# Two residual graph-convolution blocks with layer norms, using Strassen-Winograd products

A Trainium2 kernel in Tile, and a series of changes to it. Each change is traced through the code, then its result is given.

The kernel handles 128 graphs of 128 nodes and 512 features in 32 groups of four, and iteration `t` of its main loop interleaves the first two layers of group `t` with the last two layers of group `t - 1`. Each product with a 512 by 512 weight is a seven-multiplication Winograd scheme: `data_blocks` and `weight_blocks` form the operand sums, `wino_a` and `wino_b` accumulate in PSUM banks, and Scalar and Vector move the results to SBUF. The sync queue loads `XT`, `AR`, `AT` and `X`, and `degrees` sends reciprocal degrees through DRAM to broadcast them into `R`, from which `normalized` makes `AH`. `layernorm` takes statistics on Vector, forms the reciprocal deviation on GpSimd with `OP.pow`, and applies both on Vector. Tracked dependences between tiles order the engines, pools rotate the slots of each tag, and `pinned` keeps chosen instructions in program order.

## The reference

~~~python
import numpy as np
import jax
import jax.numpy as jnp
def _softmax(x, axis=-1):
    return jax.nn.softmax(x, axis=axis)
def _gelu(x):
    return jax.nn.gelu(x, approximate=True)
def _silu(x):
    return jax.nn.silu(x)
def _sigmoid(x):
    return jax.nn.sigmoid(x)
def _layernorm(x, axis=-1, eps=1e-5):
    m = jnp.mean(x, axis=axis, keepdims=True)
    v = jnp.var(x, axis=axis, keepdims=True)
    return (x - m) / jnp.sqrt(v + eps)
def _scatter_add(tgt, idx, src, axis=0):
    return tgt.at[idx].add(src)
def _segment_sum(src, seg, n):
    return jax.ops.segment_sum(src, seg, n)
kernel_name = 'mk_adj_resnorm_d2_adj_512_2768ad'
def setup_inputs(seed: int = 0):
    np.random.seed(seed)
    _w = jnp.asarray
    def _rec_inputs():
        import jax
        import jax.numpy as jnp
        _gk = jax.random.key(seed)
        x = -0.0003929 + 0.9999 * jax.random.normal(jax.random.fold_in(_gk, 1), (128, 128, 512), jnp.float32)
        _a = jax.random.bernoulli(jax.random.fold_in(_gk, 2), 0.0625, (128, 128, 128))
        _a = jnp.logical_or(_a, jnp.swapaxes(_a, -1, -2))
        _a = jnp.logical_or(_a, jnp.eye(128, dtype=bool))
        _af = _a.astype(jnp.float32)
        _af = _af * jax.random.uniform(jax.random.fold_in(_gk, 3), (128, 128, 128), jnp.float32, 0.05, 1)
        adj = _af
        return x, adj
    x, adj = _rec_inputs()
    def _L0_gnn_setup():
        import jax, jax.numpy as jnp
        import numpy as np
        EPS = 1e-06
        key = jax.random.key(seed)
        k1, k2, k3 = jax.random.split(key, 3)
        B, N, F, O = (8, 4096, 512, 512)
        x = jax.random.normal(k1, (B, N, F), dtype=jnp.float32)
        adj = jax.random.uniform(k2, (B, N, N), dtype=jnp.float32)
        W = jax.random.normal(k3, (O, 2 * F), dtype=jnp.float32) * (1.0 / np.sqrt(2 * F))
        return {'x': x, 'adj': adj, 'W': W}
    _L0_gnn_all = _L0_gnn_setup()
    _L0_gnn_in = {k: v for k, v in _L0_gnn_all.items() if k in ('W', )}
    del _L0_gnn_all
    def _L1_gnn_setup():
        import jax, jax.numpy as jnp
        import numpy as np
        B, N, F_IN, F_HID, F_OUT = (32, 1024, 512, 512, 512)
        def _gcn_layer(x, adj, W, b):
            support = jnp.einsum('bnf,fh->bnh', x, W)
            return jnp.einsum('bnm,bmh->bnh', adj, support) + b
        key = jax.random.key(seed)
        ks = jax.random.split(key, 8)
        def xavier(k, fan_in, fan_out):
            bound = float(np.sqrt(6.0 / (fan_in + fan_out)))
            return jax.random.uniform(k, (fan_in, fan_out), jnp.float32, -bound, bound)
        return {'batch_graph': jax.random.normal(ks[0], (B, N, F_IN), jnp.float32), 'adj': jax.random.uniform(ks[1], (B, N, N), jnp.float32), 'W1': xavier(ks[2], F_IN, F_HID), 'b1': jnp.zeros((F_HID,), jnp.float32), 'W2': xavier(ks[3], F_HID, F_HID), 'b2': jnp.zeros((F_HID,), jnp.float32), 'W3': xavier(ks[4], F_HID, F_OUT), 'b3': jnp.zeros((F_OUT,), jnp.float32)}
    _L1_gnn_all = _L1_gnn_setup()
    _L1_gnn_in = {k: v for k, v in _L1_gnn_all.items() if k in ('W1', 'b1', 'W2', 'b2', 'W3', 'b3', )}
    del _L1_gnn_all
    return {
        "x": x,
        "adj": adj,
        "L0_gnn_W": _L0_gnn_in["W"],
        "L1_gnn_W1": _L1_gnn_in["W1"],
        "L1_gnn_b1": _L1_gnn_in["b1"],
        "L1_gnn_W2": _L1_gnn_in["W2"],
        "L1_gnn_b2": _L1_gnn_in["b2"],
        "L1_gnn_W3": _L1_gnn_in["W3"],
        "L1_gnn_b3": _L1_gnn_in["b3"],
    }
def reference(x, adj, L0_gnn_W, L1_gnn_W1, L1_gnn_b1, L1_gnn_W2, L1_gnn_b2, L1_gnn_W3, L1_gnn_b3):
    import jax
    import jax.numpy as jnp
    def _L0_gnn_ref(x, adj, W):
        import jax, jax.numpy as jnp
        import numpy as np
        EPS = 1e-06
        deg = jnp.sum(adj, axis=-1, keepdims=True)
        agg = jnp.einsum('bij,bjf->bif', adj, x) / jnp.maximum(deg, EPS)
        cat = jnp.concatenate([x, agg], axis=2)
        out = jnp.einsum('bnf,of->bno', cat, W)
        return jax.nn.relu(out)
    def _L1_gnn_ref(batch_graph, adj, W1, b1, W2, b2, W3, b3):
        import jax, jax.numpy as jnp
        import numpy as np
        B, N, F_IN, F_HID, F_OUT = (32, 1024, 512, 512, 512)
        def _gcn_layer(x, adj, W, b):
            support = jnp.einsum('bnf,fh->bnh', x, W)
            return jnp.einsum('bnm,bmh->bnh', adj, support) + b
        x = jax.nn.relu(_gcn_layer(batch_graph, adj, W1, b1))
        x = jax.nn.relu(_gcn_layer(x, adj, W2, b2))
        out = _gcn_layer(x, adj, W3, b3)
        return out
    x = _layernorm(x + _L0_gnn_ref(x, adj, L0_gnn_W), axis=-1)
    x = _layernorm(x + _L1_gnn_ref(x, adj, L1_gnn_W1, L1_gnn_b1, L1_gnn_W2, L1_gnn_b2, L1_gnn_W3, L1_gnn_b3), axis=-1)
    return x
~~~

## The kernel

This version passes the check below.

~~~python
from contextlib import ExitStack
import concourse.bass as bass
import concourse.tile as tile
from concourse import mybir
from concourse._compat import with_exitstack
F32 = mybir.dt.float32
AF = mybir.ActivationFunctionType
OP = mybir.AluOpType
AX = mybir.AxisListType
P = 128
G = 4
DEG_EPS = 1e-6
LN_EPS = 1e-5
@with_exitstack
def gnn_resnorm_kernel(
    ctx: ExitStack,
    tc: tile.TileContext,
    x: bass.AP,
    xT: bass.AP,
    adj: bass.AP,
    adjT: bass.AP,
    w0T: bass.AP,
    w1: bass.AP,
    b1: bass.AP,
    w2: bass.AP,
    b2: bass.AP,
    w3: bass.AP,
    b3: bass.AP,
    out: bass.AP,
):
    nc = tc.nc
    NG, _, _, F = x.shape
    C = F // P
    H = F // 2
    assert F == 512 and x.shape[1] == P and x.shape[2] == G
    consts = ctx.enter_context(tc.tile_pool(name="consts", bufs=1))
    loads = ctx.enter_context(tc.tile_pool(name="loads", bufs=2))
    work = ctx.enter_context(tc.tile_pool(name="work", bufs=1))
    small = ctx.enter_context(tc.tile_pool(name="small", bufs=4))
    dram = ctx.enter_context(tc.tile_pool(name="dram", bufs=4, space=bass.MemoryType.DRAM))
    psum = ctx.enter_context(tc.tile_pool(name="psum", bufs=8, space=bass.MemoryType.PSUM))
    X, XT, AT, AR, AH, R = {}, {}, {}, {}, {}, {}
    XA, Y, U, G1, GA, H1, HA, S2, H2, KA, S3, OUT = ({} for _ in range(12))
    CHAIN = {}
    def pinned(ins):
        return tc.keep_in_program_order(ins)
    def add(dst, a, b, op=OP.add, engine=None):
        return (engine or nc.vector).tensor_tensor(dst, a, b, op=op)
    def weight(w, name):
        t = consts.tile([P, C, F], F32, tag=name, name=name)
        nc.sync.dma_start(t, w.rearrange("(c p) o -> p c o", p=P))
        return t
    def weight_blocks(w, name):
        b00, b01 = w[:, 0:2, 0:H], w[:, 0:2, H:F]
        b10, b11 = w[:, 2:4, 0:H], w[:, 2:4, H:F]
        t = consts.tile([P, 3, 2, H], F32, tag=f"{name}_t", name=f"{name}_t")
        t2, t3, t4 = (t[:, i] for i in range(3))
        add(t3, b11, b01, OP.subtract)
        add(b01, b01, b00, OP.subtract)
        add(t2, b11, b01, OP.subtract)
        add(t4, b10, t2, OP.subtract)
        return {1: b00, 2: b10, 3: b11, 4: t4, 5: b01, 6: t2, 7: t3}
    def data_blocks(t, name, pin=False):
        a00, a01 = t[:, 0:2, 0:2, :], t[:, 2:4, 0:2, :]
        a10, a11 = t[:, 0:2, 2:4, :], t[:, 2:4, 2:4, :]
        s = work.tile([P, 3, 2, 2, P], F32, tag="xs" if pin else "as", name=f"{name}_s", bufs=1 if pin else 2)
        s1, s2, s4 = (s[:, i] for i in range(3))
        for dst, a, b, op in (
            (s1, a10, a11, OP.add),
            (s2, s1, a00, OP.subtract),
            (a10, a00, a10, OP.subtract),
            (s4, a01, s2, OP.subtract),
        ):
            ins = add(dst, a, b, op, nc.gpsimd)
            if pin:
                pinned(ins)
        return {1: a00, 2: a01, 3: s4, 4: a11, 5: s1, 6: s2, 7: a10}
    def bias_cols(b, name):
        t = consts.tile([P, C], F32, tag=name, name=name)
        nc.sync.dma_start(t, b.rearrange("(c p) -> p c", p=P))
        return t
    def load(q):
        XT[q] = loads.tile([P, C, G, P], F32, tag="xT", name=f"xT_{q}")
        pinned(nc.sync.dma_start(XT[q], xT[q]))
        AR[q] = loads.tile([P, G, P], F32, tag="ar", name=f"ar_{q}")
        pinned(nc.sync.dma_start(AR[q], adj[q]))
        AT[q] = loads.tile([P, G, P], F32, tag="at", name=f"at_{q}", bufs=3)
        pinned(nc.sync.dma_start(AT[q], adjT[q]))
    def load_rows(q):
        X[q] = loads.tile([P, G, F], F32, tag="x", name=f"x_{q}", bufs=1)
        pinned(nc.sync.dma_start(X[q], x[q]))
    def degrees(q):
        d = small.tile([P, G], F32, tag="deg", name=f"deg_{q}")
        pinned(nc.vector.tensor_reduce(d, AR[q], axis=AX.X, op=OP.add))
        pinned(nc.vector.tensor_scalar(d, d, DEG_EPS, None, op0=OP.max))
        pinned(nc.vector.reciprocal(d, d))
        dd = dram.tile([G, P], F32, tag="dd", name=f"dd_{q}")
        pinned(nc.sync.dma_start(dd.rearrange("g i -> i g"), d))
        R[q] = loads.tile([P, G, P], F32, tag="r", name=f"r_{q}", bufs=1)
        pinned(
            nc.sync.dma_start(
                R[q], bass.AP(tensor=dd.tensor, offset=dd.offset, ap=[[0, P], [P, G], [1, P]])
            )
        )
    def normalized(q):
        AH[q] = loads.tile([P, G, P], F32, tag="ah", name=f"ah_{q}")
        pinned(nc.vector.tensor_tensor(AH[q], AT[q], R[q], op=OP.mult))
    neg_half = consts.tile([P, 2], F32, tag="neg_half", name="neg_half")
    nc.vector.memset(neg_half, -0.5)
    wb_raw = weight(w0T[F : 2 * F], "wb")
    load(0)
    wa_raw = weight(w0T[0:F], "wa")
    wb_sb = weight_blocks(wb_raw, "wb")
    XA[0] = data_blocks(XT[0], "x_0", pin=True)
    wa_sb = weight_blocks(wa_raw, "wa")
    degrees(0)
    load_rows(0)
    w1_raw = weight(w1, "w1")
    b1_sb = bias_cols(b1, "b1")
    w2_raw = weight(w2, "w2")
    b2_sb = bias_cols(b2, "b2")
    w3_raw = weight(w3, "w3")
    b3_sb = consts.tile([P, F], F32, tag="b3", name="b3")
    nc.sync.dma_start(b3_sb, bass.AP(tensor=b3.tensor, offset=b3.offset, ap=[[0, P], [1, F]]))
    normalized(0)
    w1_sb = weight_blocks(w1_raw, "w1")
    w2_sb = weight_blocks(w2_raw, "w2")
    w3_sb = weight_blocks(w3_raw, "w3")
    def bank(name):
        return psum.tile([P, 2, H], F32, tag="ps", name=name)
    def copied(p, name):
        t = work.tile([P, 2, H], F32, tag="s", name=name, bufs=6)
        nc.scalar.copy(t, p)
        return t
    def product(p, a, b, k, start, transposed):
        for o in range(2):
            for c in range(2):
                if transposed:
                    lhsT, rhs = b[k][:, c, o * P : (o + 1) * P], a[k][:, c].rearrange("p g n -> p (g n)")
                else:
                    lhsT, rhs = a[k][:, c, o, :], b[k][:, c, :]
                nc.tensor.matmul(
                    p[:, o, :], lhsT, rhs, start=start and o == 0 and c == 0, stop=c == 1, skip_group_check=True
                )
    def aggregate(p, q, m, n):
        for j in range(2):
            g = 2 * m + j
            nc.tensor.matmul(
                p[:, j, :], AH[q][:, g, :], Y[q][:, g, n * H : (n + 1) * H],
                start=False, stop=True, skip_group_check=True,
            )
    def wino_a(key, a, b, c00, c11, transposed=False, inner=None):
        py, pz, px = bank(f"{key}_y"), bank(f"{key}_z"), bank(f"{key}_x")
        product(py, a, b, 1, True, transposed)
        s1 = copied(py, f"{key}_s1")
        product(pz, a, b, 5, True, transposed)
        product(py, a, b, 6, False, transposed)
        s2 = copied(py, f"{key}_s2")
        product(px, a, b, 2, True, transposed)
        if inner is not None:
            add(s2, s2, pz)
            inner(px, 0, 0)
        c00(s1, px)
        product(py, a, b, 7, False, transposed)
        s3 = copied(py, f"{key}_s3")
        if inner is None:
            c11(s3, pz)
        CHAIN[key] = py, pz, s2, s3
    def wino_b(key, a, b, c10, c01, c11=None, transposed=False, inner=None):
        py, pz, s2, s3 = CHAIN.pop(key)
        if inner is not None:
            inner(pz, 1, 1)
            c11(s3, pz)
        product(py, a, b, 4, False, transposed)
        if inner is not None:
            inner(py, 1, 0)
        c10(py)
        if inner is not None:
            pv = bank(f"{key}_v")
            product(pv, a, b, 3, True, transposed)
            inner(pv, 0, 1)
            c01(s2, pv)
        else:
            product(pz, a, b, 3, False, transposed)
            c01(s2, pz)
    def rows(t, m, n):
        return t[:, 2 * m : 2 * m + 2, n * H : (n + 1) * H]
    def cols(t, m, n):
        return t[:, 2 * n : 2 * n + 2, 2 * m : 2 * m + 2, :]
    def sums_to(t, m, n):
        return lambda s, p: add(rows(t, m, n), p, s)
    def layernorm(t, gs, name, store=None):
        k = len(gs)
        mv = small.tile([P, k, 2], F32, tag="mv", name=f"mv_{name}")
        for i, g in enumerate(gs):
            st = small.tile([P, 6], F32, tag="st", name=f"st_{name}_{i}")
            nc.vector.bn_stats(st, t[:, g, :])
            nc.vector.bn_aggr(mv[:, i, :], st)
        rstd = small.tile([P, 2, k], F32, tag="rstd", name=f"rstd_{name}")
        nc.gpsimd.tensor_scalar(rstd[:, 0, :], mv[:, :, 1], LN_EPS, None, op0=OP.add)
        nc.gpsimd.tensor_tensor(rstd[:, 1, :], rstd[:, 0, :], neg_half[:, 0:k], op=OP.pow)
        for i, g in enumerate(gs):
            nc.vector.tensor_scalar(
                t[:, g, :], t[:, g, :], mv[:, i, 0:1], rstd[:, 1, i : i + 1], op0=OP.subtract, op1=OP.mult
            )
    def seg_y_a(q):
        Y[q] = work.tile([P, G, F], F32, tag="row", name=f"y_{q}", bufs=2)
        wino_a(f"y_{q}", XA[q], wb_sb, sums_to(Y[q], 0, 0), sums_to(Y[q], 1, 1))
    def seg_y_b(q):
        wino_b(
            f"y_{q}", XA[q], wb_sb, lambda p: nc.scalar.copy(rows(Y[q], 1, 0), p), sums_to(Y[q], 0, 1)
        )
    def residual(q, m, n):
        def f(s, p):
            u = rows(U[q], m, n)
            add(u, p, s)
            nc.vector.scalar_tensor_tensor(u, u, 0.0, rows(X[q], m, n), op0=OP.max, op1=OP.add)
        return f
    def seg_l0_a(q):
        U[q] = work.tile([P, G, F], F32, tag="u", name=f"u_{q}", bufs=2)
        wino_a(
            f"l0_{q}", XA[q], wa_sb, residual(q, 0, 0), None,
            inner=lambda p, m, n: aggregate(p, q, m, n),
        )
    def seg_l0_b(q):
        wino_b(
            f"l0_{q}", XA[q], wa_sb,
            lambda p: nc.vector.scalar_tensor_tensor(
                rows(U[q], 1, 0), p, 0.0, rows(X[q], 1, 0), op0=OP.max, op1=OP.add
            ),
            residual(q, 0, 1),
            residual(q, 1, 1),
            inner=lambda p, m, n: aggregate(p, q, m, n),
        )
        for m in range(2):
            layernorm(U[q], (2 * m, 2 * m + 1), f"0_{q}_{m}")
    def seg_g1(q, gs):
        if gs[0] == 0:
            G1[q] = work.tile([P, C, G, P], F32, tag="T", name=f"g1_{q}", bufs=2)
        for g in gs:
            p = bank(f"g1_{q}_{g}").rearrange("p a (b n) -> p (a b) n", n=P)
            for c in range(C):
                nc.tensor.matmul(p[:, c, :], U[q][:, g, c * P : (c + 1) * P], AT[q][:, g, :], start=True, stop=True)
            nc.scalar.copy(G1[q][:, :, g, :], p)
        if gs[-1] == G - 1:
            GA[q] = data_blocks(G1[q], f"g1_{q}")
    def with_b3(q):
        for g in range(G):
            pinned(add(U[q][:, g, :], U[q][:, g, :], b3_sb, OP.add, nc.gpsimd))
    def relu_cols(q, c, m0, m1):
        t = H1[q][:, c, 2 * m0 : 2 * m1, :]
        nc.scalar.activation(t, t, AF.Relu, bias=b1_sb[:, c : c + 1])
    def sums_cols(q, m, n):
        def f(s, p):
            add(cols(H1[q], m, n), p.rearrange("p o (g n) -> p o g n", n=P), s.rearrange("p o (g n) -> p o g n", n=P))
            if (m, n) == (0, 0):
                relu_cols(q, 0, 0, 1)
                relu_cols(q, 1, 0, 1)
            if (m, n) == (0, 1):
                relu_cols(q, 2, 0, 2)
                relu_cols(q, 3, 0, 2)
        return f
    def seg_h1_a(q):
        H1[q] = work.tile([P, C, G, P], F32, tag="T", name=f"h1_{q}", bufs=2)
        wino_a(f"h1_{q}", GA[q], w1_sb, sums_cols(q, 0, 0), sums_cols(q, 1, 1), transposed=True)
    def seg_h1_b(q):
        def c10(p):
            for o in range(2):
                nc.scalar.activation(
                    H1[q][:, o, 2:4, :], p[:, o, :].rearrange("p (g n) -> p g n", n=P), AF.Relu, bias=b1_sb[:, o : o + 1]
                )
        wino_b(f"h1_{q}", GA[q], w1_sb, c10, sums_cols(q, 0, 1), transposed=True)
        HA[q] = data_blocks(H1[q], f"h1_{q}")
    def seg_s2_a(q):
        S2[q] = work.tile([P, G, F], F32, tag="row", name=f"s2_{q}", bufs=2)
        wino_a(f"s2_{q}", HA[q], w2_sb, sums_to(S2[q], 0, 0), sums_to(S2[q], 1, 1))
    def seg_s2_b(q):
        wino_b(
            f"s2_{q}", HA[q], w2_sb, lambda p: nc.scalar.copy(rows(S2[q], 1, 0), p), sums_to(S2[q], 0, 1)
        )
    def seg_h2(q):
        H2[q] = work.tile([P, C, G, P], F32, tag="T", name=f"h2_{q}", bufs=2)
        for o in range(C):
            p = bank(f"h2_{q}_{o}").rearrange("p a (b n) -> p (a b) n", n=P)
            for g in range(G):
                nc.tensor.matmul(p[:, g, :], S2[q][:, g, o * P : (o + 1) * P], AT[q][:, g, :], start=True, stop=True)
            nc.scalar.activation(H2[q][:, o], p, AF.Relu, bias=b2_sb[:, o : o + 1])
        KA[q] = data_blocks(H2[q], f"h2_{q}")
    def seg_s3_a(q):
        S3[q] = work.tile([P, G, F], F32, tag="row", name=f"s3_{q}", bufs=2)
        wino_a(f"s3_{q}", KA[q], w3_sb, sums_to(S3[q], 0, 0), sums_to(S3[q], 1, 1))
    def seg_s3_b(q):
        wino_b(
            f"s3_{q}", KA[q], w3_sb, lambda p: nc.scalar.copy(rows(S3[q], 1, 0), p), sums_to(S3[q], 0, 1)
        )
    def seg_last(q, gs):
        o = work.tile([P, 2, F], F32, tag="o", name=f"o_{q}_{gs[0]}", bufs=3)
        for i, g in enumerate(gs):
            p = bank(f"o_{q}_{g}").rearrange("p a n -> p (a n)")
            nc.tensor.matmul(p, AT[q][:, g, :], S3[q][:, g, :], start=True, stop=True)
            nc.vector.tensor_tensor(o[:, i, :], p, U[q][:, g, :], op=OP.add)
        layernorm(o, (0, 1), f"1_{q}_{gs[0]}")
        nc.sync.dma_start(out[q][:, gs[0] : gs[0] + 2, :], o)
    for t in range(NG + 1):
        new, old, more = t < NG, t >= 1, t + 1 < NG
        if more:
            load(t + 1)
        if new:
            seg_y_a(t)
        if old:
            seg_s2_a(t - 1)
            with_b3(t - 1)
        if new:
            seg_y_b(t)
        if old:
            seg_s2_b(t - 1)
        if new:
            seg_l0_a(t)
        if old:
            seg_h2(t - 1)
        if new:
            seg_l0_b(t)
        if old:
            seg_s3_a(t - 1)
        if more:
            load_rows(t + 1)
            degrees(t + 1)
        if new:
            seg_g1(t, (0, 1))
        if old:
            seg_s3_b(t - 1)
        if new:
            seg_g1(t, (2, 3))
        if old:
            seg_last(t - 1, (0, 1))
        if new:
            seg_h1_a(t)
        if old:
            seg_last(t - 1, (2, 3))
        if more:
            XA[t + 1] = data_blocks(XT[t + 1], f"x_{t + 1}", pin=True)
            normalized(t + 1)
        if new:
            seg_h1_b(t)
def kernel(**inputs):
    import numpy as np
    import concourse.bacc as bacc
    from concourse.bass_utils import run_bass_kernel_spmd
    def host(name, axes=None):
        a = np.asarray(inputs[name])
        return np.ascontiguousarray(a if axes is None else a.transpose(axes))
    B, N, F = 128, 128, 512
    NG, C = B // G, F // P
    x = np.asarray(inputs["x"]).reshape(NG, G, N, F)
    adj = np.asarray(inputs["adj"]).reshape(NG, G, N, N)
    arrays = {
        "in_x_dram": np.ascontiguousarray(x.transpose(0, 2, 1, 3)),
        "in_xT_dram": np.ascontiguousarray(x.reshape(NG, G, N, C, P).transpose(0, 4, 3, 1, 2)),
        "in_adj_dram": np.ascontiguousarray(adj.transpose(0, 2, 1, 3)),
        "in_adjT_dram": np.ascontiguousarray(adj.transpose(0, 3, 1, 2)),
        "in_w0T_dram": host("L0_gnn_W", (1, 0)),
        "in_w1_dram": host("L1_gnn_W1"),
        "in_b1_dram": host("L1_gnn_b1"),
        "in_w2_dram": host("L1_gnn_W2"),
        "in_b2_dram": host("L1_gnn_b2"),
        "in_w3_dram": host("L1_gnn_W3"),
        "in_b3_dram": host("L1_gnn_b3"),
    }
    nc = bacc.Bacc("TRN2", target_bir_lowering=False, num_devices=1)
    args = [
        nc.dram_tensor(name, a.shape, mybir.dt.from_np(a.dtype), kind="ExternalInput").ap()
        for name, a in arrays.items()
    ]
    args.append(nc.dram_tensor("out_0_dram", (NG, N, G, F), F32, kind="ExternalOutput").ap())
    with tile.TileContext(nc) as tc:
        gnn_resnorm_kernel(tc, *args)
    r = run_bass_kernel_spmd(nc, [arrays], core_ids=[0])
    out = r.results[0]["out_0_dram"]
    return np.ascontiguousarray(out.transpose(0, 2, 1, 3)).reshape(B, N, F)
~~~

## The check

Each version is built for the chip and then run in the instruction-level simulator with its race detector on. The run must end, and the outputs must be finite and agree with the reference within bounds. A version can fail by a data race (a PSUM bank conflict among them), a semaphore race, a deadlock, NaN or inf, wrong values, a read of memory that it has not written, or a refusal by the build. The simulator fills memory that was never written with NaN and refuses most reads of bytes that still belong to an earlier tile. Tile gives a tile its slot at its first write; tiles of one tag take their slots in the order in which the code first writes them, while other ready work may be reordered; a deadlock over slots is found when the kernel is built.

## Change 1, to the kernel above

~~~diff
--- before.py
+++ after.py
@@ -103,7 +103,7 @@
             )
         )
     def normalized(q):
-        AH[q] = loads.tile([P, G, P], F32, tag="ah", name=f"ah_{q}")
+        AH[q] = loads.tile([P, G, P], F32, tag="ah", name=f"ah_{q}", bufs=1)
         pinned(nc.vector.tensor_tensor(AH[q], AT[q], R[q], op=OP.mult))
     neg_half = consts.tile([P, 2], F32, tag="neg_half", name="neg_half")
     nc.vector.memset(neg_half, -0.5)
@@ -122,7 +122,6 @@
     w3_raw = weight(w3, "w3")
     b3_sb = consts.tile([P, F], F32, tag="b3", name="b3")
     nc.sync.dma_start(b3_sb, bass.AP(tensor=b3.tensor, offset=b3.offset, ap=[[0, P], [1, F]]))
-    normalized(0)
     w1_sb = weight_blocks(w1_raw, "w1")
     w2_sb = weight_blocks(w2_raw, "w2")
     w3_sb = weight_blocks(w3_raw, "w3")
@@ -149,10 +148,12 @@
                 p[:, j, :], AH[q][:, g, :], Y[q][:, g, n * H : (n + 1) * H],
                 start=False, stop=True, skip_group_check=True,
             )
-    def wino_a(key, a, b, c00, c11, transposed=False, inner=None):
+    def wino_a(key, a, b, c00, c11, transposed=False, inner=None, after_s1=None):
         py, pz, px = bank(f"{key}_y"), bank(f"{key}_z"), bank(f"{key}_x")
         product(py, a, b, 1, True, transposed)
         s1 = copied(py, f"{key}_s1")
+        if after_s1 is not None:
+            after_s1()
         product(pz, a, b, 5, True, transposed)
         product(py, a, b, 6, False, transposed)
         s2 = copied(py, f"{key}_s2")
@@ -205,7 +206,10 @@
             )
     def seg_y_a(q):
         Y[q] = work.tile([P, G, F], F32, tag="row", name=f"y_{q}", bufs=2)
-        wino_a(f"y_{q}", XA[q], wb_sb, sums_to(Y[q], 0, 0), sums_to(Y[q], 1, 1))
+        wino_a(
+            f"y_{q}", XA[q], wb_sb, sums_to(Y[q], 0, 0), sums_to(Y[q], 1, 1),
+            after_s1=(lambda: finish_h1(q - 1)) if q >= 1 else None,
+        )
     def seg_y_b(q):
         wino_b(
             f"y_{q}", XA[q], wb_sb, lambda p: nc.scalar.copy(rows(Y[q], 1, 0), p), sums_to(Y[q], 0, 1)
@@ -249,16 +253,16 @@
             pinned(add(U[q][:, g, :], U[q][:, g, :], b3_sb, OP.add, nc.gpsimd))
     def relu_cols(q, c, m0, m1):
         t = H1[q][:, c, 2 * m0 : 2 * m1, :]
-        nc.scalar.activation(t, t, AF.Relu, bias=b1_sb[:, c : c + 1])
+        return nc.scalar.activation(t, t, AF.Relu, bias=b1_sb[:, c : c + 1])
     def sums_cols(q, m, n):
         def f(s, p):
             add(cols(H1[q], m, n), p.rearrange("p o (g n) -> p o g n", n=P), s.rearrange("p o (g n) -> p o g n", n=P))
             if (m, n) == (0, 0):
                 relu_cols(q, 0, 0, 1)
                 relu_cols(q, 1, 0, 1)
-            if (m, n) == (0, 1):
-                relu_cols(q, 2, 0, 2)
-                relu_cols(q, 3, 0, 2)
+            if (m, n) == (1, 1):
+                relu_cols(q, 2, 1, 2)
+                relu_cols(q, 3, 1, 2)
         return f
     def seg_h1_a(q):
         H1[q] = work.tile([P, C, G, P], F32, tag="T", name=f"h1_{q}", bufs=2)
@@ -270,6 +274,9 @@
                     H1[q][:, o, 2:4, :], p[:, o, :].rearrange("p (g n) -> p g n", n=P), AF.Relu, bias=b1_sb[:, o : o + 1]
                 )
         wino_b(f"h1_{q}", GA[q], w1_sb, c10, sums_cols(q, 0, 1), transposed=True)
+    def finish_h1(q):
+        pinned(relu_cols(q, 2, 0, 1))
+        pinned(relu_cols(q, 3, 0, 1))
         HA[q] = data_blocks(H1[q], f"h1_{q}")
     def seg_s2_a(q):
         S2[q] = work.tile([P, G, F], F32, tag="row", name=f"s2_{q}", bufs=2)
@@ -307,11 +314,14 @@
             load(t + 1)
         if new:
             seg_y_a(t)
+        else:
+            finish_h1(t - 1)
         if old:
             seg_s2_a(t - 1)
             with_b3(t - 1)
         if new:
             seg_y_b(t)
+            normalized(t)
         if old:
             seg_s2_b(t - 1)
         if new:
@@ -339,7 +349,6 @@
             seg_last(t - 1, (2, 3))
         if more:
             XA[t + 1] = data_blocks(XT[t + 1], f"x_{t + 1}", pin=True)
-            normalized(t + 1)
         if new:
             seg_h1_b(t)
 def kernel(**inputs):
~~~

The last `relu_cols` calls and `data_blocks` for `H1` move into `finish_h1`, run in the next iteration, while `normalized(t)` moves after `seg_y_b(t)` and `AH` gets one slot. Two things are to be checked: whether every quarter of `H1[q]` receives bias and Relu once before `data_blocks` reads it, and whether `AH`'s slot is rewritten only after the previous group's `aggregate` reads.

Quarter (m, n) of `H1[q]` is feature blocks 2n and 2n+1 of graphs 2m and 2m+1. After their sums, (0, 0) gets `relu_cols(q, 0, 0, 1)` and `relu_cols(q, 1, 0, 1)`, and (1, 1) gets `relu_cols(q, 2, 1, 2)` and `relu_cols(q, 3, 1, 2)`. `c10` writes (1, 0) with bias and `AF.Relu` fused. Quarter (0, 1) is summed in `seg_h1_b` and finished by `relu_cols(q, 2, 0, 1)` and `relu_cols(q, 3, 0, 1)` directly above `data_blocks`. Each quarter is treated once. `finish_h1(q - 1)` covers groups 0 to 30 through `after_s1` and the `else` covers group 31, always ahead of `seg_s2_a(t - 1)`.

`AH[t]` is written after `seg_y_b(t)` and read by four `aggregate` calls of two matmuls in `seg_l0_a(t)` and `seg_l0_b(t)`. Those eight reads precede `normalized(t + 1)` in code order and need nothing from it, so the single slot is released and then rewritten. `R`'s one slot is refilled by `degrees(t + 1)`, which follows `normalized(t)`, so each `AH` sees its own degrees.

Verdict: it passes the check.

Result: the version passed the check.

## Change 2, to the kernel above

~~~diff
--- before.py
+++ after.py
@@ -249,16 +249,16 @@
             pinned(add(U[q][:, g, :], U[q][:, g, :], b3_sb, OP.add, nc.gpsimd))
     def relu_cols(q, c, m0, m1):
         t = H1[q][:, c, 2 * m0 : 2 * m1, :]
-        nc.scalar.activation(t, t, AF.Relu, bias=b1_sb[:, c : c + 1])
+        return nc.scalar.activation(t, t, AF.Relu, bias=b1_sb[:, c : c + 1])
     def sums_cols(q, m, n):
         def f(s, p):
             add(cols(H1[q], m, n), p.rearrange("p o (g n) -> p o g n", n=P), s.rearrange("p o (g n) -> p o g n", n=P))
             if (m, n) == (0, 0):
                 relu_cols(q, 0, 0, 1)
                 relu_cols(q, 1, 0, 1)
-            if (m, n) == (0, 1):
-                relu_cols(q, 2, 0, 2)
-                relu_cols(q, 3, 0, 2)
+            if (m, n) == (1, 1):
+                relu_cols(q, 2, 1, 2)
+                relu_cols(q, 3, 1, 2)
         return f
     def seg_h1_a(q):
         H1[q] = work.tile([P, C, G, P], F32, tag="T", name=f"h1_{q}", bufs=2)
@@ -312,6 +312,7 @@
             with_b3(t - 1)
         if new:
             seg_y_b(t)
+            normalized(t)
         if old:
             seg_s2_b(t - 1)
         if new:
@@ -339,7 +340,6 @@
             seg_last(t - 1, (2, 3))
         if more:
             XA[t + 1] = data_blocks(XT[t + 1], f"x_{t + 1}", pin=True)
-            normalized(t + 1)
         if new:
             seg_h1_b(t)
 def kernel(**inputs):
~~~

The Relu calls on column blocks 2 and 3 of `H1` move from the `(0, 1)` quarter to the `(1, 1)` quarter with a narrower range, and `normalized(t)` moves after `seg_y_b(t)`. Two things are to be checked: whether `AH[q]` is written from `R[q]` before `aggregate` reads it, and whether every quarter of `H1[q]` receives `b1_sb` and Relu before `data_blocks` reads it.

`degrees(t)` fills `R[t]` in setup or in iteration t − 1, and `normalized(t)` now stands between `seg_y_b(t)` and `seg_l0_a(t)`, whose `aggregate` calls read `AH[t]`. Group 0 is normalized in setup and again in iteration 0. `AH[0]` then names the second tile, in the other of the tag's two slots, built from the same `AT[0]` and `R[0]`; `degrees(1)` refills `R` only later in that iteration. The first place holds.

`cols(H1[q], 0, 1)` is `H1[q][:, 2:4, 0:2, :]`, feature blocks 2 and 3 of graphs 0 and 1. `sums_cols(q, 0, 1)` writes it in `seg_h1_b`, and for (0, 1) both conditions in `f`, `(0, 0)` and `(1, 1)`, are false. The moved calls `relu_cols(q, 2, 1, 2)` and `relu_cols(q, 3, 1, 2)` touch graphs 2 and 3. `data_blocks(H1[q], f"h1_{q}")` follows at once and takes that quarter as `a01`.

`b1` is all zeros, so the lost bias costs nothing, but the negative sums survive. Half the hidden features of 64 of the 128 graphs enter `S2` without Relu, and the output departs from the reference.

Verdict: it gives wrong values.

Result: the version gave wrong values.

~~~text
output 0 (128, 128, 512): relative error 4.733e-01 (under 2e-2 is asked for); farthest at (109, 27, 385): -2.404459238052368 for 0.706807017326355
~~~

## Change 3, on top of change 1

~~~diff
--- before.py
+++ after.py
@@ -103,7 +103,7 @@
             )
         )
     def normalized(q):
-        AH[q] = loads.tile([P, G, P], F32, tag="ah", name=f"ah_{q}", bufs=1)
+        AH[q] = loads.tile([P, G, P], F32, tag="ah", name=f"ah_{q}")
         pinned(nc.vector.tensor_tensor(AH[q], AT[q], R[q], op=OP.mult))
     neg_half = consts.tile([P, 2], F32, tag="neg_half", name="neg_half")
     nc.vector.memset(neg_half, -0.5)
@@ -122,6 +122,7 @@
     w3_raw = weight(w3, "w3")
     b3_sb = consts.tile([P, F], F32, tag="b3", name="b3")
     nc.sync.dma_start(b3_sb, bass.AP(tensor=b3.tensor, offset=b3.offset, ap=[[0, P], [1, F]]))
+    normalized(0)
     w1_sb = weight_blocks(w1_raw, "w1")
     w2_sb = weight_blocks(w2_raw, "w2")
     w3_sb = weight_blocks(w3_raw, "w3")
@@ -197,12 +198,14 @@
             st = small.tile([P, 6], F32, tag="st", name=f"st_{name}_{i}")
             nc.vector.bn_stats(st, t[:, g, :])
             nc.vector.bn_aggr(mv[:, i, :], st)
-        rstd = small.tile([P, 2, k], F32, tag="rstd", name=f"rstd_{name}")
+        rstd = small.tile([P, 3, k], F32, tag="rstd", name=f"rstd_{name}")
         nc.gpsimd.tensor_scalar(rstd[:, 0, :], mv[:, :, 1], LN_EPS, None, op0=OP.add)
         nc.gpsimd.tensor_tensor(rstd[:, 1, :], rstd[:, 0, :], neg_half[:, 0:k], op=OP.pow)
+        nc.gpsimd.tensor_scalar(rstd[:, 0, :], mv[:, :, 0], -1.0, None, op0=OP.mult)
+        nc.gpsimd.tensor_tensor(rstd[:, 2, :], rstd[:, 0, :], rstd[:, 1, :], op=OP.mult)
         for i, g in enumerate(gs):
-            nc.vector.tensor_scalar(
-                t[:, g, :], t[:, g, :], mv[:, i, 0:1], rstd[:, 1, i : i + 1], op0=OP.subtract, op1=OP.mult
+            nc.scalar.activation(
+                t[:, g, :], t[:, g, :], AF.Identity, bias=rstd[:, 2, i : i + 1], scale=rstd[:, 1, i : i + 1]
             )
     def seg_y_a(q):
         Y[q] = work.tile([P, G, F], F32, tag="row", name=f"y_{q}", bufs=2)
@@ -321,7 +324,6 @@
             with_b3(t - 1)
         if new:
             seg_y_b(t)
-            normalized(t)
         if old:
             seg_s2_b(t - 1)
         if new:
@@ -349,6 +351,7 @@
             seg_last(t - 1, (2, 3))
         if more:
             XA[t + 1] = data_blocks(XT[t + 1], f"x_{t + 1}", pin=True)
+            normalized(t + 1)
         if new:
             seg_h1_b(t)
 def kernel(**inputs):
~~~

The `normalized` calls and `AH`'s two slots return to their earlier form, and `layernorm` applies its result by a Scalar `activation` whose bias comes from two GpSimd instructions. Two things are to be checked: whether `rstd[:, 0, :]` is overwritten only after the `pow` has read it, and whether `AH[t + 1]` is written from `R[t + 1]` without disturbing an `AH` tile still to be read.

Four GpSimd lines use `rstd`: row 0 takes variance plus `LN_EPS`, `OP.pow` reads row 0 into row 1, row 0 is rewritten as minus the mean, and row 0 × row 1 goes to row 2. The Trainium skill's GPSIMD page says core k serves partitions 16k to 16k+15 of every instruction and starts the next after its share of the current one. All four span the same partitions, so each core's `pow` share is done before that core rewrites row 0; the tracked dependence on the tile orders them too. The activation waits for rows 1 and 2 and forms t × row 1 − mean × row 1, the layer norm.

`normalized(t + 1)` stands just before `seg_h1_b(t)` in iteration t, after `degrees(t + 1)` filled `R[t + 1]` in that iteration. `R`'s single slot was free then, because `normalized(t)` ran in iteration t − 1, or in setup for t = 0. With two `AH` slots, `AH[t + 1]` takes the slot of `AH[t - 1]`, whose eight `aggregate` matmuls belong to iteration t − 1. `AH[t]` keeps the other slot.

Verdict: it passes the check.

Result: the version passed the check.
